# A flag-guarded general path for the second layer's four edge kinds, with peeled first trips in the load, store and layer-1 loops

A Trainium2 kernel in raw Bass, reviewed for correctness before it was run.

## The reference

~~~python
import numpy as np
import jax
import jax.numpy as jnp
def _softmax(x, axis=-1):
    return jax.nn.softmax(x, axis=axis)
def _gelu(x):
    return jax.nn.gelu(x, approximate=True)
def _silu(x):
    return jax.nn.silu(x)
def _sigmoid(x):
    return jax.nn.sigmoid(x)
def _layernorm(x, axis=-1, eps=1e-05):
    m = jnp.mean(x, axis=axis, keepdims=True)
    v = jnp.var(x, axis=axis, keepdims=True)
    return (x - m) / jnp.sqrt(v + eps)
def _scatter_add(tgt, idx, src, axis=0):
    return tgt.at[idx].add(src)
def _segment_sum(src, seg, n):
    return jax.ops.segment_sum(src, seg, n)
kernel_name = 'mk_adj_preln_d2_adj_r2_98bc9c'
def setup_inputs(seed: int=0):
    np.random.seed(seed)
    _w = jnp.asarray
    def _rec_inputs():
        import jax
        import jax.numpy as jnp
        _gk = jax.random.key(seed)
        x = -0.0002928 + 1 * jax.random.normal(jax.random.fold_in(_gk, 1), (16, 512, 128), jnp.float32)
        _w = (1.0 + jnp.arange(512, dtype=jnp.float32)) ** (-0.5)
        _w = _w / _w.mean()
        _pij = jnp.clip(0.0078125 * _w[:, None] * _w[None, :], 0.0, 1.0)
        _a = jax.random.uniform(jax.random.fold_in(_gk, 2), (16, 512, 512)) < _pij
        adj = _a.astype(jnp.int32)
        return (x, adj)
    x, adj = _rec_inputs()
    def _L0_gnn_setup():
        import jax, jax.numpy as jnp
        import numpy as np
        ALPHA = 0.2
        NEG_BIG = -9000000000000000.0
        key = jax.random.key(seed)
        k1, k2, k3, k4 = jax.random.split(key, 4)
        bs, N, Fin, Fout = (4, 2048, 128, 128)
        inp = jax.random.normal(k1, (bs, N, Fin), dtype=jnp.float32)
        adj = jax.random.randint(k2, (bs, N, N), 0, 2, dtype=jnp.int32)
        W = jax.random.normal(k3, (Fin, Fout), dtype=jnp.float32) * (1.414 / np.sqrt(Fin))
        a = jax.random.normal(k4, (2 * Fout, 1), dtype=jnp.float32) * 0.1
        return {'input': inp, 'adj': adj, 'W': W, 'a': a}
    _L0_gnn_all = _L0_gnn_setup()
    _L0_gnn_in = {k: v for k, v in _L0_gnn_all.items() if k in ('W', 'a')}
    del _L0_gnn_all
    def _L1_gnn_setup():
        import jax, jax.numpy as jnp
        import numpy as np
        B, S, D = (64, 256, 128)
        def _leaky(x):
            return jnp.where(x >= 0, x, 0.2 * x)
        key = jax.random.key(seed)
        k = jax.random.split(key, 6)
        stdv = 1.0 / np.sqrt(D)
        return {'hidden': jax.random.normal(k[0], (B, S, D), dtype=jnp.float32), 'adj': jax.random.randint(k[1], (B, S, S), 0, 5, dtype=jnp.int32), 'a0': jax.random.uniform(k[2], (D, 1), jnp.float32, -stdv, stdv), 'a1': jax.random.uniform(k[3], (D, 1), jnp.float32, -stdv, stdv), 'a2': jax.random.uniform(k[4], (D, 1), jnp.float32, -stdv, stdv), 'a3': jax.random.uniform(k[5], (D, 1), jnp.float32, -stdv, stdv), 'bias': jnp.zeros((D,), dtype=jnp.float32)}
    _L1_gnn_all = _L1_gnn_setup()
    _L1_gnn_in = {k: v for k, v in _L1_gnn_all.items() if k in ('a0', 'a1', 'a2', 'a3', 'bias')}
    del _L1_gnn_all
    return {'x': x, 'adj': adj, 'L0_gnn_W': _L0_gnn_in['W'], 'L0_gnn_a': _L0_gnn_in['a'], 'L1_gnn_a0': _L1_gnn_in['a0'], 'L1_gnn_a1': _L1_gnn_in['a1'], 'L1_gnn_a2': _L1_gnn_in['a2'], 'L1_gnn_a3': _L1_gnn_in['a3'], 'L1_gnn_bias': _L1_gnn_in['bias']}
def reference(x, adj, L0_gnn_W, L0_gnn_a, L1_gnn_a0, L1_gnn_a1, L1_gnn_a2, L1_gnn_a3, L1_gnn_bias):
    import jax
    import jax.numpy as jnp
    def _L0_gnn_ref(input, adj, W, a):
        import jax, jax.numpy as jnp
        import numpy as np
        ALPHA = 0.2
        NEG_BIG = -9000000000000000.0
        h = jnp.matmul(input, W)
        Fout = W.shape[1]
        a1 = a[:Fout, 0]
        a2 = a[Fout:, 0]
        f1 = jnp.einsum('bnf,f->bn', h, a1)
        f2 = jnp.einsum('bnf,f->bn', h, a2)
        e = jax.nn.leaky_relu(f1[:, :, None] + f2[:, None, :], negative_slope=ALPHA)
        logits = jnp.where(adj > 0, e, NEG_BIG)
        attention = jax.nn.softmax(logits, axis=1)
        h_prime = jnp.matmul(attention, h)
        return jax.nn.elu(h_prime)
    def _L1_gnn_ref(hidden, adj, a0, a1, a2, a3, bias):
        import jax, jax.numpy as jnp
        import numpy as np
        B, S, D = (64, 256, 128)
        def _leaky(x):
            return jnp.where(x >= 0, x, 0.2 * x)
        h = hidden
        def e_of(a):
            return _leaky(jnp.einsum('bid,bjd->bij', h * a[:, 0], h))
        e0, e1, e2, e3 = (e_of(a0), e_of(a1), e_of(a2), e_of(a3))
        neg_inf = jnp.float32(-jnp.finfo(e0.dtype).max)
        alpha = jnp.where(adj == 1, e0, neg_inf)
        alpha = jnp.where(adj == 2, e1, alpha)
        alpha = jnp.where(adj == 3, e2, alpha)
        alpha = jnp.where(adj == 4, e3, alpha)
        alpha = jax.nn.sigmoid(alpha)
        return jnp.einsum('bij,bjd->bid', alpha, h) + bias
    h = jnp.maximum(_layernorm(x, axis=-1), 0.0)
    x = x + _L0_gnn_ref(h, adj, L0_gnn_W, L0_gnn_a)
    h = jnp.maximum(_layernorm(x, axis=-1), 0.0)
    x = x + _L1_gnn_ref(h, adj, L1_gnn_a0, L1_gnn_a1, L1_gnn_a2, L1_gnn_a3, L1_gnn_bias)
    return x
_drawn_inputs = setup_inputs
def setup_inputs(seed=0):
    import zlib
    import numpy as np
    out = dict(_drawn_inputs(seed))
    spreads = {'L1_gnn_bias': (0.0, 0.1)}
    factors = {}
    for name, (base, spread) in spreads.items():
        noise = np.random.default_rng([zlib.crc32(name.encode()), seed]).standard_normal(out[name].shape)
        drawn = base * np.exp(spread * noise) if base else spread * noise
        out[name] = jnp.asarray(drawn.astype(out[name].dtype))
    for name, factor in factors.items():
        out[name] = (out[name] * factor).astype(out[name].dtype)
    return out
~~~

## The kernel before

This version passed the check below.

~~~python
from contextlib import ExitStack
import concourse.bass as bass
from concourse import mybir
P = 128
ALU = mybir.AluOpType
ACT = mybir.ActivationFunctionType
F32 = mybir.dt.float32
BF16 = mybir.dt.bfloat16
I32 = mybir.dt.int32
F32R = mybir.dt.float32r
AX = mybir.AxisListType
SLOPE = 0.2
EPS = 1e-5
BIG = float(2 ** 55)
OTHER_BITS = ~0x3F803F80
def at_least(value):
    return max(value, 0) if isinstance(value, int) else value
class Batch:
    def __init__(self, i, k):
        self.inside = i is not None
        self.n = k if i is None else 2 * i + k
        self.q = k % 2
        self.half = k // 2 if i is None else i + k // 2
def build(nc, x, adj, W, a, a0, a1, a2, a3, bias, out):
    B, N, D = x.shape
    C = N // P
    STAT = 6
    assert N == 4 * P and D == P and B % 2 == 0
    x_rows = x.rearrange("b (p c) d -> p b c d", c=C)
    adj_rows = adj.rearrange("b (p c) j -> p b c j", c=C)
    out_rows = out.rearrange("b (p c) d -> p b c d", c=C)
    with ExitStack() as ctx:
        def sb(name, shape, dt=F32):
            return ctx.enter_context(nc.sbuf_tensor(name, shape, dt))
        def sem(name):
            return ctx.enter_context(nc.semaphore(name))
        rows = sb("rows", [P, B, C, D])
        pen = sb("pen", [P, B, C, N], BF16)
        W_aug = sb("W_aug", [P, D])
        WT = sb("WT", [P, P])
        a_cols = sb("a_cols", [P, 2])
        wa = sb("wa", [P, 2])
        wa1_twice = sb("wa1_twice", [P, 64])
        ones_r = sb("ones_r", [64, P], F32R)
        gate = sb("gate", [P, 4])
        bias_col = sb("bias_col", [P, 1])
        ident = sb("ident", [P, P])
        ident_bf = sb("ident_bf", [P, P], BF16)
        minus_half = sb("minus_half", [P, C])
        seen = sb("seen", [P, C * N // 2], I32)
        seen_f = sb("seen_f", [P, C * N // 2], BF16)
        odd = sb("odd", [P, 1])
        flag = sb("flag", [1, 1], I32)
        stats = sb("stats", [P, C, STAT])
        mean_var = sb("mean_var", [P, 2, C, 2])
        var_eps = sb("var_eps", [P, 2, C])
        rstd = sb("rstd", [P, 2, C])
        xn = sb("xn", [P, C, D])
        h2 = sb("h2", [P, 2, C, D])
        hT = sb("hT", [P, 2, N])
        ahT = sb("ahT", [P, 2, N])
        f1_parts = sb("f1_parts", [64, N], F32R)
        f2_x4 = sb("f2_x4", [P, C])
        top = sb("top", [P, C])
        neg_top = sb("neg_top", [P, C])
        total = sb("total", [P, C])
        inv_total = sb("inv_total", [P, C])
        logit = sb("logit", [P, 2, C, N])
        prob = sb("prob", [P, 2, C, N])
        hn = sb("hn", [P, C, D])
        oexp = sb("oexp", [P, N])
        orelu = sb("orelu", [P, N])
        u = sb("u", [P, N])
        y = sb("y", [P, N])
        res = sb("res", [P, 2, C, D])
        ps = ctx.enter_context(nc.psum_tensor("ps", [P, 8, 512], F32))
        S_BANK, H_BANK, T_BANK, F_BANK, O_BANK, OT_BANK = 0, 2, 4, 5, 6, 7
        psT, psF, psO, psOT = (ps[:, n, :] for n in (T_BANK, F_BANK, O_BANK, OT_BANK))
        psOT_rows = psOT.rearrange("p (c d) -> p c d", c=C)
        dve_tick, pool_tick, sp_tick = sem("dve_tick"), sem("pool_tick"), sem("sp_tick")
        params_in = sem("params_in")
        consts = sem("consts")
        seen_clear = sem("seen_clear")
        WT_ps = sem("WT_ps")
        WT_sb = sem("WT_sb")
        wa_ps = sem("wa_ps")
        wa_sb = sem("wa_sb")
        wide_sb = sem("wide_sb")
        x_in = [sem(f"x_in{q}") for q in range(2)]
        adj_in = [sem(f"adj_in{q}") for q in range(2)]
        bn0, mv0, ve0, rstd0, xn0 = (sem(n) for n in ("bn0", "mv0", "ve0", "rstd0", "xn0"))
        xT0, hT0, f_ps, f1_high, f1_sb, f2_sb, h_ps = (sem(n) for n in (
            "xT0", "hT0", "f_ps", "f1_high", "f1_sb", "f2_sb", "h_ps"))
        watched, pen_sb = sem("watched"), sem("pen_sb")
        s_ps, relu0, leaky0, top_sb = (sem(n) for n in ("s_ps", "relu0", "leaky0", "top_sb"))
        prob0, inv_sb, hn_sb = (sem(n) for n in ("prob0", "inv_sb", "hn_sb"))
        o_ps0, elu_parts, u_sb, oT0, rows0 = (sem(n) for n in ("o_ps0", "elu_parts", "u_sb", "oT0", "rows0"))
        flag_steps, flag_ps = sem("flag_steps"), sem("flag_ps")
        bn1, mv1, ve1, rstd1, xn1, h2_sb = (sem(n) for n in ("bn1", "mv1", "ve1", "rstd1", "xn1", "h2_sb"))
        xT1, hT1, ahT1, e_ps, relu1, leaky1, prob1 = (sem(n) for n in (
            "xT1", "hT1", "ahT1", "e_ps", "relu1", "leaky1", "prob1"))
        o_ps1, y_sb, oT1, res_sb = (sem(n) for n in ("o_ps1", "y_sb", "oT1", "res_sb"))
        stored = [sem(f"stored{q}") for q in range(2)]
        block = ctx.enter_context(nc.Block())
        LEAD, TAIL = 2, 2
        def skewed(eng, step):
            first = TAIL + TAIL % 2
            last = B - LEAD - (B - LEAD) % 2
            for t in range(-LEAD, first):
                step(None, t)
            with eng.Fori(first // 2, last // 2) as i:
                for s in range(2):
                    step(i, s)
            for t in range(last, B + TAIL):
                step(None, t)
        def has(i, k):
            return i is not None or 0 <= k < B
        def batch_rows(n):
            return rows[:, n, :, :] if isinstance(n, int) else rows[:, bass.ds(n, 1), :, :].rearrange("p b c d -> p (b c) d")
        def batch_pen(n):
            return pen[:, n, :, :] if isinstance(n, int) else pen[:, bass.ds(n, 1), :, :].rearrange("p b c j -> p (b c) j")
        PARAMS = 9
        @block.sync
        def _(sp):
            with nc.allow_non_contiguous_dma(reason="one number to a partition, once"):
                sp.dma_start(W_aug[:, :], W).then_inc(params_in, 16)
                for k in range(2):
                    sp.dma_start(a_cols[:, k:k + 1], a[k * D:(k + 1) * D, :]).then_inc(params_in, 16)
                for k, g in enumerate((a0, a1, a2, a3)):
                    sp.dma_start(gate[:, k:k + 1], g).then_inc(params_in, 16)
                sp.dma_start(bias_col[:, :], bias.rearrange("(d o) -> d o", o=1)).then_inc(params_in, 16)
            with sp.Fori(0, B // 2) as i:
                for q in range(2):
                    sp.wait_ge(x_in[q], 16 * i)
                    sp.sem_inc(sp_tick, 1)
                    sp.dma_start(batch_rows(2 * i + q), x_rows[:, bass.ds(2 * i + q, 1), :, :]
                                 .rearrange("p b c d -> p (b c) d")).then_inc(x_in[q], 16)
            with sp.Fori(0, B // 2) as i:
                for q in range(2):
                    b = Batch(i, q)
                    sp.wait_ge(stored[q], 16 * i)
                    sp.sem_inc(sp_tick, 1)
                    sp.wait_ge(res_sb, b.n + 1)
                    sp.sem_inc(sp_tick, 1)
                    sp.dma_start(out_rows[:, bass.ds(b.n, 1), :, :].rearrange("p b c d -> p (b c) d"),
                                 res[:, q, :, :]).then_inc(stored[q], 16)
            for q in range(2):
                sp.wait_ge(stored[q], 16 * (B // 2))
        @block.gpsimd
        def _(pool):
            nc.gpsimd.memset(seen[:, :], 0).then_inc(seen_clear, 1)
            nc.gpsimd.memset(wa1_twice[:, :], 0.0).then_inc(seen_clear, 1)
            nc.gpsimd.memset(ones_r[:, :].bitcast(F32), 1.0).then_inc(consts, 1)
            nc.gpsimd.memset(minus_half[:, :], -0.5).then_inc(consts, 1)
            nc.gpsimd.memset(ident[:, :], 0.0).then_inc(consts, 1)
            nc.gpsimd.memset(ident_bf[:, :], 0.0).then_inc(consts, 1)
            pool.wait_ge(consts, 4)
            for t in (ident, ident_bf):
                nc.gpsimd.affine_select(out=t[:, :], in_=t[:, :], compare_op=ALU.not_equal, fill=1.0, base=0,
                                        pattern=[[-1, P]], channel_multiplier=1).then_inc(consts, 1)
            def load_adj(b):
                pool.wait_ge(adj_in[b.q], 16 * b.half)
                pool.dma_start(batch_pen(b.n), adj_rows[:, b.n, :, :] if isinstance(b.n, int) else
                               adj_rows[:, bass.ds(b.n, 1), :, :].rearrange("p b c j -> p (b c) j")
                               ).then_inc(adj_in[b.q], 16)
            def inverse_deviation(b, mv, ve, done):
                pool.wait_ge(mv, b.n + 1)
                pool.sem_inc(pool_tick, 1)
                nc.gpsimd.tensor_scalar(var_eps[:, b.q, :], mean_var[:, b.q, :, 1], EPS, None,
                                        ALU.add).then_inc(ve, 1)
                pool.wait_ge(ve, b.n + 1)
                nc.gpsimd.tensor_tensor(rstd[:, b.q, :], var_eps[:, b.q, :], minus_half[:, :],
                                        ALU.pow).then_inc(done, 1)
            def layer0(i, t):
                if has(i, t + 2):
                    load_adj(Batch(i, t + 2))
                    inverse_deviation(Batch(i, t + 2), mv0, ve0, rstd0)
            def layer1(i, t):
                if has(i, t + 2):
                    inverse_deviation(Batch(i, t + 2), mv1, ve1, rstd1)
            skewed(pool, layer0)
            skewed(pool, layer1)
        @block.vector
        def _(dve):
            def statistics(b, bn, mv, rs):
                for c in range(C):
                    last = nc.vector.bn_stats(stats[:, c, :], batch_rows(b.n)[:, c, :])
                last.then_inc(bn, 1)
                dve.wait_ge(rs, at_least(b.n - 1))
                dve.wait_ge(bn, b.n + 1)
                dve.sem_inc(dve_tick, 1)
                for c in range(C):
                    last = nc.vector.bn_aggr(mean_var[:, b.q, c, :], stats[:, c, :])
                last.then_inc(mv, 1)
            def normalise(b, rs, xT, done):
                dve.wait_ge(rs, b.n + 1)
                dve.wait_ge(xT, b.n)
                for c in range(C):
                    last = nc.vector.tensor_scalar(xn[:, c, :], batch_rows(b.n)[:, c, :], mean_var[:, b.q, c, 0:1],
                                                   rstd[:, b.q, c:c + 1], ALU.subtract, ALU.mult)
                last.then_inc(done, 1)
            dve.wait_ge(seen_clear, 2)
            dve.wait_ge(WT_ps, 1)
            nc.vector.tensor_copy(WT[:, :], psT[:, 0:P]).then_inc(WT_sb, 1)
            dve.wait_ge(wa_ps, 1)
            nc.vector.tensor_copy(wa[:, :], psF[:, 0:2]).then_inc(wa_sb, 1)
            dve.wait_ge(wa_sb, 1)
            nc.vector.tensor_copy(wa1_twice[:, 0:1], wa[:, 0:1]).then_inc(wide_sb, 1)
            nc.vector.tensor_copy(wa1_twice[:, 32:33], wa[:, 0:1]).then_inc(wide_sb, 1)
            def layer0(i, t):
                if has(i, t - 2):
                    b = Batch(i, t - 2)
                    dve.wait_ge(oT0, b.n + 1)
                    nc.vector.scalar_tensor_tensor(batch_rows(b.n), psOT_rows, -1.0, batch_rows(b.n),
                                                   ALU.add, ALU.add).then_inc(rows0, 1)
                if has(i, t - 1):
                    b = Batch(i, t - 1)
                    dve.wait_ge(prob0, C * (b.n + 1))
                    nc.vector.reciprocal(inv_total[:, :], total[:, :]).then_inc(inv_sb, 1)
                    dve.wait_ge(inv_sb, b.n + 1)
                    dve.wait_ge(h_ps, b.n + 1)
                    dve.wait_ge(o_ps0, b.n)
                    nc.vector.tensor_tensor(hn[:, :, :], ps[:, H_BANK + b.q, :].rearrange("p (c d) -> p c d", c=C),
                                            inv_total[:, :].unsqueeze(2).to_broadcast([P, C, D]),
                                            ALU.mult).then_inc(hn_sb, 1)
                for c in range(C):
                    if has(i, t):
                        b = Batch(i, t)
                        if c == 0:
                            dve.wait_ge(prob0, C * b.n)
                        dve.wait_ge(relu0, C * b.n + c + 1)
                        dve.sem_inc(dve_tick, 1)
                        nc.vector.tensor_tensor_reduce(logit[:, b.q, c, :], ps[:, S_BANK + c % 2, :],
                                                       logit[:, b.q, c, :], SLOPE, -3.0e38, ALU.add, ALU.max,
                                                       top[:, c:c + 1]).then_inc(leaky0, 1)
                    if c == 1 and has(i, t + 1):
                        b = Batch(i, t + 1)
                        normalise(b, rstd0, xT0, xn0)
                    if c == 2 and has(i, t + 1):
                        b = Batch(i, t + 1)
                        dve.wait_ge(adj_in[b.q], 16 * (b.half + 1))
                        dve.wait_ge(watched, b.n)
                        codes = batch_pen(b.n).rearrange("p c j -> p (c j)")
                        nc.vector.tensor_tensor(seen[:, :], seen[:, :], codes.bitcast(I32),
                                                ALU.bitwise_or).then_inc(watched, 1)
                if has(i, t):
                    b = Batch(i, t)
                    dve.wait_ge(leaky0, C * (b.n + 1))
                    nc.vector.tensor_scalar(neg_top[:, :], top[:, :], -1.0, None, ALU.mult).then_inc(top_sb, 1)
                if has(i, t + 1):
                    b = Batch(i, t + 1)
                    dve.wait_ge(watched, b.n + 1)
                    codes = batch_pen(b.n)
                    nc.vector.tensor_scalar(codes, codes, 0.0, -BIG, ALU.is_le, ALU.mult).then_inc(pen_sb, 1)
                if has(i, t - 1):
                    b = Batch(i, t - 1)
                    dve.wait_ge(elu_parts, b.n + 1)
                    dve.wait_ge(oT0, b.n)
                    nc.vector.scalar_tensor_tensor(u[:, :], oexp[:, :], 1.0, orelu[:, :], ALU.min,
                                                   ALU.add).then_inc(u_sb, 1)
                if has(i, t + 2):
                    b = Batch(i, t + 2)
                    dve.wait_ge(x_in[b.q], 16 * (b.half + 1))
                    statistics(b, bn0, mv0, xn0)
                if has(i, t + 1):
                    b = Batch(i, t + 1)
                    dve.wait_ge(f_ps, b.n + 1)
                    dve.wait_ge(relu0, C * b.n)
                    nc.vector.tensor_scalar(f2_x4[:, :], psT[:, 0:C], 4.0, None, ALU.mult).then_inc(f2_sb, 1)
                    dve.wait_ge(f1_high, b.n + 1)
                    nc.vector.tensor_tensor(f1_parts[32:64, :], psF[32:64, :], f1_parts[32:64, :].bitcast(F32),
                                            ALU.subtract).then_inc(f1_sb, 1)
            skewed(dve, layer0)
            dve.wait_ge(watched, B)
            nc.vector.tensor_scalar(seen[:, :], seen[:, :], OTHER_BITS, None, ALU.bitwise_and).then_inc(flag_steps, 1)
            dve.wait_ge(flag_steps, 1)
            nc.vector.tensor_scalar(seen_f[:, :], seen[:, :], 0.0, None, ALU.not_equal).then_inc(flag_steps, 1)
            dve.wait_ge(flag_steps, 2)
            nc.vector.tensor_reduce(odd[:, :], seen_f[:, :], AX.X, ALU.max).then_inc(flag_steps, 1)
            def layer1(i, t):
                if has(i, t):
                    b = Batch(i, t)
                    dve.wait_ge(xn1, b.n + 1)
                    dve.wait_ge(o_ps1, at_least(b.n - 1))
                    nc.vector.tensor_scalar(h2[:, b.q, :, :], xn[:, :, :], 0.0, None, ALU.max).then_inc(h2_sb, 1)
                if has(i, t + 1):
                    b = Batch(i, t + 1)
                    dve.wait_ge(h2_sb, b.n)
                    normalise(b, rstd1, xT1, xn1)
                if has(i, t):
                    b = Batch(i, t)
                    for pair in range(2):
                        two = slice(2 * pair, 2 * pair + 2)
                        dve.wait_ge(relu1, 2 * b.n + pair + 1)
                        nc.vector.tensor_tensor(logit[:, b.q, two, :], ps[:, S_BANK + 2 * pair:S_BANK + 2 * pair + 2, :],
                                                logit[:, b.q, two, :], ALU.add).then_inc(leaky1, 1)
                if has(i, t + 1):
                    b = Batch(i, t + 1)
                    dve.wait_ge(hT1, b.n + 1)
                    dve.wait_ge(e_ps, at_least(2 * (b.n - 1)))
                    nc.vector.tensor_scalar(ahT[:, b.q, :], psT, 0.0, gate[:, 0:1], ALU.max, ALU.mult).then_inc(ahT1, 1)
                if has(i, t + 2):
                    b = Batch(i, t + 2)
                    dve.wait_ge(rows0, b.n + 1)
                    statistics(b, bn1, mv1, xn1)
                if has(i, t - 2):
                    b = Batch(i, t - 2)
                    dve.wait_ge(oT1, b.n + 1)
                    dve.wait_ge(stored[b.q], 16 * b.half)
                    nc.vector.tensor_tensor(res[:, b.q, :, :], psOT_rows, batch_rows(b.n), ALU.add).then_inc(res_sb, 1)
            skewed(dve, layer1)
        @block.scalar
        def _(act):
            def layer0(i, t):
                if has(i, t):
                    b = Batch(i, t)
                    act.wait_ge(f2_sb, b.n + 1)
                    for c in range(C):
                        act.wait_ge(s_ps, C * b.n + c + 1)
                        nc.scalar.activation(logit[:, b.q, c, :], ps[:, S_BANK + c % 2, :], ACT.Relu,
                                             bias=f2_x4[:, c:c + 1], scale=4.0).then_inc(relu0, 1)
                    act.wait_ge(top_sb, b.n + 1)
                    act.wait_ge(hn_sb, b.n)
                    act.wait_ge(o_ps0, at_least(b.n - 1))
                for c in range(C):
                    if c == C // 2 and has(i, t + 1):
                        b = Batch(i, t + 1)
                        act.wait_ge(xT0, b.n + 1)
                        act.wait_ge(h_ps, b.n)
                        nc.scalar.activation(hT[:, 0, :], psT, ACT.Relu).then_inc(hT0, 1)
                    if has(i, t):
                        b = Batch(i, t)
                        nc.scalar.activation(prob[:, b.q, c, :], logit[:, b.q, c, :], ACT.Exp, bias=neg_top[:, c:c + 1],
                                             accum_out=total[:, c:c + 1]).then_inc(prob0, 1)
                if has(i, t - 1):
                    b = Batch(i, t - 1)
                    act.wait_ge(o_ps0, b.n + 1)
                    act.wait_ge(u_sb, b.n)
                    nc.scalar.activation(oexp[:, :], psO, ACT.Exp)
                    nc.scalar.activation(orelu[:, :], psO, ACT.Relu).then_inc(elu_parts, 1)
                if has(i, t + 1):
                    b = Batch(i, t + 1)
                    act.wait_ge(f_ps, b.n + 1)
                    act.wait_ge(s_ps, C * b.n)
                    nc.scalar.activation(f1_parts[:, :], psF[0:64, :], ACT.Copy).then_inc(f1_high, 1)
            skewed(act, layer0)
            def layer1(i, t):
                for pair in range(2):
                    if has(i, t):
                        b = Batch(i, t)
                        two = slice(2 * pair, 2 * pair + 2)
                        act.wait_ge(prob1, at_least(2 * (b.n - 2) + pair + 1))
                        act.wait_ge(e_ps, 2 * b.n + pair + 1)
                        nc.scalar.activation(logit[:, b.q, two, :], ps[:, S_BANK + 2 * pair:S_BANK + 2 * pair + 2, :],
                                             ACT.Relu, scale=4.0).then_inc(relu1, 1)
                for pair in range(2):
                    if has(i, t):
                        b = Batch(i, t)
                        two = slice(2 * pair, 2 * pair + 2)
                        act.wait_ge(leaky1, 2 * b.n + pair + 1)
                        act.wait_ge(o_ps1, at_least(b.n - 1))
                        nc.scalar.activation(prob[:, b.q, two, :], logit[:, b.q, two, :], ACT.Sigmoid,
                                             scale=SLOPE).then_inc(prob1, 1)
                    if pair == 0 and has(i, t + 1):
                        b = Batch(i, t + 1)
                        act.wait_ge(xT1, b.n + 1)
                        act.wait_ge(e_ps, at_least(2 * (b.n - 1)))
                        nc.scalar.activation(hT[:, b.q, :], psT, ACT.Relu).then_inc(hT1, 1)
                if has(i, t - 1):
                    b = Batch(i, t - 1)
                    act.wait_ge(o_ps1, b.n + 1)
                    act.wait_ge(oT1, b.n)
                    nc.scalar.activation(y[:, :], psO, ACT.Identity, bias=bias_col[:, 0:1]).then_inc(y_sb, 1)
            act.wait_ge(params_in, 16 * (PARAMS - 1))
            skewed(act, layer1)
        @block.tensor
        def _(pe):
            pe.wait_ge(params_in, 16 * (PARAMS - 1))
            pe.wait_ge(consts, 6)
            nc.tensor.transpose(psT[:, 0:P], W_aug[:, :], ident[:, :]).then_inc(WT_ps, 1)
            pe.wait_ge(WT_sb, 1)
            nc.tensor.matmul(psF[:, 0:2], WT[:, :], a_cols[:, :], start=True, stop=True).then_inc(wa_ps, 1)
            pe.wait_ge(wide_sb, 2)
            def transpose_rows(dst, src, done):
                for c in range(C):
                    last = nc.tensor.transpose(dst[:, c * P:(c + 1) * P], src[:, c * P:(c + 1) * P], ident[:, :])
                last.then_inc(done, 1)
            def penalise(bank, b, cj):
                for ci in range(C):
                    last = nc.tensor.matmul(ps[:, bank, ci * P:(ci + 1) * P],
                                            batch_pen(b.n)[:, ci, cj:N:C], ident_bf[:, :],
                                            start=False, stop=ci == C - 1, skip_group_check=True)
                return last
            def arguments(b, c):
                bank = S_BANK + c % 2
                if c == 0:
                    pe.wait_ge(f1_sb, b.n + 1)
                    pe.wait_ge(pen_sb, b.n + 1)
                pe.wait_ge(leaky0, at_least(C * b.n + c - 1))
                nc.tensor.matmul(ps[:, bank, :], ones_r[:, :], f1_parts[:, :], start=True, stop=False,
                                 skip_group_check=True)
                penalise(bank, b, c).then_inc(s_ps, 1)
            def layer0(i, t):
                for c in range(C):
                    if has(i, t):
                        arguments(Batch(i, t), c)
                    if c and has(i, t - 1):
                        b = Batch(i, t - 1)
                        if c == 1:
                            pe.wait_ge(hn_sb, b.n + 1)
                            pe.wait_ge(elu_parts, b.n)
                        for k in ([c - 1] if c < C - 1 else [c - 1, c]):
                            last = nc.tensor.matmul(psO, hn[:, k, :], prob[:, b.q, k, :], start=(k == 0),
                                                    stop=(k == C - 1), skip_group_check=True)
                        if c == C - 1:
                            last.then_inc(o_ps0, 1)
                if has(i, t + 1):
                    b = Batch(i, t + 1)
                    pe.wait_ge(xn0, b.n + 1)
                    pe.wait_ge(f2_sb, b.n)
                    transpose_rows(psT, xn[:, :, :].rearrange("p c d -> p (c d)"), xT0)
                    pe.wait_ge(hT0, b.n + 1)
                    pe.wait_ge(f1_sb, b.n)
                    nc.tensor.matmul(psF[0:64, :], wa1_twice[:, :], hT[:, 0, :], start=True, stop=True)
                    for c in range(C):
                        last = nc.tensor.matmul(psT[:, c:c + 1], hT[:, 0, c * P:(c + 1) * P], wa[:, 1:2],
                                                start=True, stop=True)
                    last.then_inc(f_ps, 1)
                    pe.wait_ge(hn_sb, at_least(b.n - 1))
                    for c in range(C):
                        last = nc.tensor.matmul(ps[:, H_BANK + b.q, c * D:(c + 1) * D], hT[:, 0, c * P:(c + 1) * P],
                                                W_aug[:, :], start=True, stop=True)
                    last.then_inc(h_ps, 1)
                if has(i, t - 1):
                    b = Batch(i, t - 1)
                    pe.wait_ge(u_sb, b.n + 1)
                    pe.wait_ge(rows0, b.n)
                    transpose_rows(psOT, u, oT0)
            skewed(pe, layer0)
            def products(b, pair):
                if pair == 0:
                    pe.wait_ge(hT1, b.n + 1)
                    pe.wait_ge(ahT1, b.n + 1)
                pe.wait_ge(leaky1, at_least(2 * b.n + pair - 1))
                for c in (2 * pair, 2 * pair + 1):
                    nc.tensor.matmul(ps[:, S_BANK + c, :], ahT[:, b.q, c * P:(c + 1) * P], hT[:, b.q, :],
                                     start=True, stop=False, skip_group_check=True)
                    last = penalise(S_BANK + c, b, c)
                last.then_inc(e_ps, 1)
            def layer1(i, t):
                if has(i, t):
                    products(Batch(i, t), 0)
                if has(i, t + 1):
                    b = Batch(i, t + 1)
                    pe.wait_ge(xn1, b.n + 1)
                    pe.wait_ge(hT1, b.n)
                    pe.wait_ge(ahT1, b.n)
                    transpose_rows(psT, xn[:, :, :].rearrange("p c d -> p (c d)"), xT1)
                if has(i, t):
                    products(Batch(i, t), 1)
                if has(i, t - 2):
                    b = Batch(i, t - 2)
                    pe.wait_ge(y_sb, b.n + 1)
                    pe.wait_ge(res_sb, b.n)
                    transpose_rows(psOT, y, oT1)
                if has(i, t - 1):
                    b = Batch(i, t - 1)
                    pe.wait_ge(h2_sb, b.n + 1)
                    pe.wait_ge(prob1, 2 * (b.n + 1))
                    pe.wait_ge(y_sb, b.n)
                    for c in range(C):
                        last = nc.tensor.matmul(psO, h2[:, b.q, c, :], prob[:, b.q, c, :], start=(c == 0),
                                                stop=(c == C - 1))
                    last.then_inc(o_ps1, 1)
            pe.wait_ge(rows0, B)
            skewed(pe, layer1)
_INS = ['x', 'adj', 'L0_gnn_W', 'L0_gnn_a', 'L1_gnn_a0', 'L1_gnn_a1', 'L1_gnn_a2', 'L1_gnn_a3', 'L1_gnn_bias']
_OUTS = [((16, 512, 128), 'float32')]
def kernel(**inputs):
    import numpy as _np
    import concourse.bacc as _bacc
    from concourse import mybir as _mybir
    from concourse.bass_utils import run_bass_kernel_spmd as _run
    nc = _bacc.Bacc("TRN2", target_bir_lowering=False, num_devices=1)
    arrays, args = {}, []
    for name in _INS:
        a = _np.ascontiguousarray(inputs[name])
        arrays[f"in_{name}_dram"] = a
        args.append(nc.dram_tensor(f"in_{name}_dram", a.shape, _mybir.dt.from_np(a.dtype), kind="ExternalInput").ap())
    for i, (shape, dtype) in enumerate(_OUTS):
        dt = _mybir.dt.from_np(_np.dtype(dtype))
        args.append(nc.dram_tensor(f"out_{i}_dram", shape, dt, kind="ExternalOutput").ap())
    build(nc, *args)
    r = _run(nc, [arrays], core_ids=[0])
    got = tuple(r.results[0][f"out_{i}_dram"] for i in range(len(_OUTS)))
    return got[0]
~~~

## The change

The fast second layer handles only adjacency codes 0 and 1. This version reduces the bits already gathered in `seen` to one integer `flag`, which every engine loads and branches on. If another code was seen, a serial path recomputes layer 1 batch by batch for all four kinds, accumulates the four products in `psO` and overwrites the output. The first trips of the x loads, the stores and the layer-1 pipeline are peeled so that waits inside those loops start above zero, and the parameter and constant counts are brought up to date.

~~~diff
--- before.py
+++ after.py
@@ -40,8 +40,9 @@
         WT = sb("WT", [P, P])
         a_cols = sb("a_cols", [P, 2])
         wa = sb("wa", [P, 2])
         wa1_twice = sb("wa1_twice", [P, 64])
+        ones = sb("ones", [P, 1])
         ones_r = sb("ones_r", [64, P], F32R)
         gate = sb("gate", [P, 4])
         bias_col = sb("bias_col", [P, 1])
         ident = sb("ident", [P, P])
@@ -100,12 +101,18 @@
         xT1, hT1, ahT1, e_ps, relu1, leaky1, prob1 = (sem(n) for n in (
             "xT1", "hT1", "ahT1", "e_ps", "relu1", "leaky1", "prob1"))
         o_ps1, y_sb, oT1, res_sb = (sem(n) for n in ("o_ps1", "y_sb", "oT1", "res_sb"))
         stored = [sem(f"stored{q}") for q in range(2)]
+        flag_sb = sem("flag_sb")
+        g_turn, g_adj, g_bn, g_mv, g_ve, g_rstd, g_xn, g_h2 = (sem(n) for n in (
+            "g_turn", "g_adj", "g_bn", "g_mv", "g_ve", "g_rstd", "g_xn", "g_h2"))
+        g_xT, g_hT, g_pen, g_ahT, g_e, g_relu, g_leaky, g_prob = (sem(n) for n in (
+            "g_xT", "g_hT", "g_pen", "g_ahT", "g_e", "g_relu", "g_leaky", "g_prob"))
+        g_o, g_y, g_oT, g_res, g_stored = (sem(n) for n in ("g_o", "g_y", "g_oT", "g_res", "g_stored"))
+        g_codes, g_pens = pen[:, 0, :, :], [pen[:, 1 + k, :, :] for k in range(4)]
         block = ctx.enter_context(nc.Block())
         LEAD, TAIL = 2, 2
-        def skewed(eng, step):
-            first = TAIL + TAIL % 2
+        def skewed(eng, step, first):
             last = B - LEAD - (B - LEAD) % 2
             for t in range(-LEAD, first):
                 step(None, t)
             with eng.Fori(first // 2, last // 2) as i:
@@ -118,9 +125,12 @@
         def batch_rows(n):
             return rows[:, n, :, :] if isinstance(n, int) else rows[:, bass.ds(n, 1), :, :].rearrange("p b c d -> p (b c) d")
         def batch_pen(n):
             return pen[:, n, :, :] if isinstance(n, int) else pen[:, bass.ds(n, 1), :, :].rearrange("p b c j -> p (b c) j")
-        PARAMS = 9
+        def dram_batch(t, n):
+            return t[:, n, :, :] if isinstance(n, int) else t[:, bass.ds(n, 1), :, :].rearrange("p b c d -> p (b c) d")
+        PARAMS = 8
+        KINDS = 4
         @block.sync
         def _(sp):
             with nc.allow_non_contiguous_dma(reason="one number to a partition, once"):
                 sp.dma_start(W_aug[:, :], W).then_inc(params_in, 16)
@@ -128,42 +138,56 @@
                     sp.dma_start(a_cols[:, k:k + 1], a[k * D:(k + 1) * D, :]).then_inc(params_in, 16)
                 for k, g in enumerate((a0, a1, a2, a3)):
                     sp.dma_start(gate[:, k:k + 1], g).then_inc(params_in, 16)
                 sp.dma_start(bias_col[:, :], bias.rearrange("(d o) -> d o", o=1)).then_inc(params_in, 16)
-            with sp.Fori(0, B // 2) as i:
+            def load_x(b):
+                sp.dma_start(batch_rows(b.n), dram_batch(x_rows, b.n)).then_inc(x_in[b.q], 16)
+            def store(b):
+                sp.wait_ge(res_sb, b.n + 1)
+                sp.sem_inc(sp_tick, 1)
+                sp.dma_start(dram_batch(out_rows, b.n), res[:, b.q, :, :]).then_inc(stored[b.q], 16)
+            for q in range(2):
+                load_x(Batch(None, q))
+            with sp.Fori(1, B // 2) as i:
                 for q in range(2):
                     sp.wait_ge(x_in[q], 16 * i)
                     sp.sem_inc(sp_tick, 1)
-                    sp.dma_start(batch_rows(2 * i + q), x_rows[:, bass.ds(2 * i + q, 1), :, :]
-                                 .rearrange("p b c d -> p (b c) d")).then_inc(x_in[q], 16)
-            with sp.Fori(0, B // 2) as i:
+                    load_x(Batch(i, q))
+            for q in range(2):
+                store(Batch(None, q))
+            with sp.Fori(1, B // 2) as i:
                 for q in range(2):
-                    b = Batch(i, q)
                     sp.wait_ge(stored[q], 16 * i)
                     sp.sem_inc(sp_tick, 1)
-                    sp.wait_ge(res_sb, b.n + 1)
-                    sp.sem_inc(sp_tick, 1)
-                    sp.dma_start(out_rows[:, bass.ds(b.n, 1), :, :].rearrange("p b c d -> p (b c) d"),
-                                 res[:, q, :, :]).then_inc(stored[q], 16)
+                    store(Batch(i, q))
             for q in range(2):
                 sp.wait_ge(stored[q], 16 * (B // 2))
+            sp.wait_ge(flag_sb, 1)
+            with sp.If(sp.value_load(flag[0:1, 0:1], min_val=0, max_val=1) > 0):
+                sp.sem_inc(g_turn, 1)
+                with sp.Fori(0, B) as n:
+                    sp.wait_ge(g_res, n + 1)
+                    sp.sem_inc(sp_tick, 1)
+                    sp.dma_start(dram_batch(out_rows, n), res[:, 0, :, :]).then_inc(g_stored, 16)
+                    sp.wait_ge(g_stored, 16 * n + 16)
+                    sp.sem_inc(g_turn, 1)
+            sp.end_ifs()
         @block.gpsimd
         def _(pool):
             nc.gpsimd.memset(seen[:, :], 0).then_inc(seen_clear, 1)
             nc.gpsimd.memset(wa1_twice[:, :], 0.0).then_inc(seen_clear, 1)
+            nc.gpsimd.memset(ones[:, :], 1.0).then_inc(consts, 1)
             nc.gpsimd.memset(ones_r[:, :].bitcast(F32), 1.0).then_inc(consts, 1)
             nc.gpsimd.memset(minus_half[:, :], -0.5).then_inc(consts, 1)
             nc.gpsimd.memset(ident[:, :], 0.0).then_inc(consts, 1)
             nc.gpsimd.memset(ident_bf[:, :], 0.0).then_inc(consts, 1)
-            pool.wait_ge(consts, 4)
+            pool.wait_ge(consts, 5)
             for t in (ident, ident_bf):
                 nc.gpsimd.affine_select(out=t[:, :], in_=t[:, :], compare_op=ALU.not_equal, fill=1.0, base=0,
                                         pattern=[[-1, P]], channel_multiplier=1).then_inc(consts, 1)
             def load_adj(b):
                 pool.wait_ge(adj_in[b.q], 16 * b.half)
-                pool.dma_start(batch_pen(b.n), adj_rows[:, b.n, :, :] if isinstance(b.n, int) else
-                               adj_rows[:, bass.ds(b.n, 1), :, :].rearrange("p b c j -> p (b c) j")
-                               ).then_inc(adj_in[b.q], 16)
+                pool.dma_start(batch_pen(b.n), dram_batch(adj_rows, b.n)).then_inc(adj_in[b.q], 16)
             def inverse_deviation(b, mv, ve, done):
                 pool.wait_ge(mv, b.n + 1)
                 pool.sem_inc(pool_tick, 1)
                 nc.gpsimd.tensor_scalar(var_eps[:, b.q, :], mean_var[:, b.q, :, 1], EPS, None,
@@ -177,10 +201,22 @@
                     inverse_deviation(Batch(i, t + 2), mv0, ve0, rstd0)
             def layer1(i, t):
                 if has(i, t + 2):
                     inverse_deviation(Batch(i, t + 2), mv1, ve1, rstd1)
-            skewed(pool, layer0)
-            skewed(pool, layer1)
+            skewed(pool, layer0, 2)
+            skewed(pool, layer1, 4)
+            pool.wait_ge(flag_sb, 1)
+            with pool.If(pool.value_load(flag[0:1, 0:1], min_val=0, max_val=1) > 0):
+                with pool.Fori(0, B) as n:
+                    pool.wait_ge(g_turn, n + 1)
+                    pool.sem_inc(pool_tick, 1)
+                    pool.dma_start(g_codes, dram_batch(adj_rows, n)).then_inc(g_adj, 16)
+                    pool.wait_ge(g_mv, n + 1)
+                    pool.sem_inc(pool_tick, 1)
+                    nc.gpsimd.tensor_scalar(var_eps[:, 0, :], mean_var[:, 0, :, 1], EPS, None, ALU.add).then_inc(g_ve, 1)
+                    pool.wait_ge(g_ve, n + 1)
+                    nc.gpsimd.tensor_tensor(rstd[:, 0, :], var_eps[:, 0, :], minus_half[:, :], ALU.pow).then_inc(g_rstd, 1)
+            pool.end_ifs()
         @block.vector
         def _(dve):
             def statistics(b, bn, mv, rs):
                 for c in range(C):
@@ -269,9 +305,9 @@
                     nc.vector.tensor_scalar(f2_x4[:, :], psT[:, 0:C], 4.0, None, ALU.mult).then_inc(f2_sb, 1)
                     dve.wait_ge(f1_high, b.n + 1)
                     nc.vector.tensor_tensor(f1_parts[32:64, :], psF[32:64, :], f1_parts[32:64, :].bitcast(F32),
                                             ALU.subtract).then_inc(f1_sb, 1)
-            skewed(dve, layer0)
+            skewed(dve, layer0, 2)
             dve.wait_ge(watched, B)
             nc.vector.tensor_scalar(seen[:, :], seen[:, :], OTHER_BITS, None, ALU.bitwise_and).then_inc(flag_steps, 1)
             dve.wait_ge(flag_steps, 1)
             nc.vector.tensor_scalar(seen_f[:, :], seen[:, :], 0.0, None, ALU.not_equal).then_inc(flag_steps, 1)
@@ -307,9 +343,44 @@
                     b = Batch(i, t - 2)
                     dve.wait_ge(oT1, b.n + 1)
                     dve.wait_ge(stored[b.q], 16 * b.half)
                     nc.vector.tensor_tensor(res[:, b.q, :, :], psOT_rows, batch_rows(b.n), ALU.add).then_inc(res_sb, 1)
-            skewed(dve, layer1)
+            skewed(dve, layer1, 4)
+            dve.wait_ge(flag_ps, 1)
+            nc.vector.tensor_scalar(flag[:, :], psF[0:1, 0:1], 1.0, None, ALU.min).then_inc(flag_sb, 1)
+            dve.wait_ge(flag_sb, 1)
+            with dve.If(dve.value_load(flag[0:1, 0:1], min_val=0, max_val=1) > 0):
+                with dve.Fori(0, B) as n:
+                    dve.wait_ge(g_turn, n + 1)
+                    for c in range(C):
+                        last = nc.vector.bn_stats(stats[:, c, :], batch_rows(n)[:, c, :])
+                    last.then_inc(g_bn, 1)
+                    dve.wait_ge(g_bn, n + 1)
+                    dve.sem_inc(dve_tick, 1)
+                    for c in range(C):
+                        last = nc.vector.bn_aggr(mean_var[:, 0, c, :], stats[:, c, :])
+                    last.then_inc(g_mv, 1)
+                    dve.wait_ge(g_rstd, n + 1)
+                    for c in range(C):
+                        last = nc.vector.tensor_scalar(xn[:, c, :], batch_rows(n)[:, c, :], mean_var[:, 0, c, 0:1],
+                                                       rstd[:, 0, c:c + 1], ALU.subtract, ALU.mult)
+                    last.then_inc(g_xn, 1)
+                    dve.wait_ge(g_xn, n + 1)
+                    nc.vector.tensor_scalar(h2[:, 0, :, :], xn[:, :, :], 0.0, None, ALU.max).then_inc(g_h2, 1)
+                    dve.wait_ge(g_adj, 16 * n + 16)
+                    for k in range(KINDS):
+                        last = nc.vector.tensor_scalar(g_pens[k], g_codes, float(k + 1), -BIG, ALU.not_equal, ALU.mult)
+                    last.then_inc(g_pen, 1)
+                    dve.wait_ge(g_hT, n + 1)
+                    for k in range(KINDS):
+                        nc.vector.tensor_scalar(ahT[:, 0, :], psT, 0.0, gate[:, k:k + 1], ALU.max,
+                                                ALU.mult).then_inc(g_ahT, 1)
+                        dve.wait_ge(g_relu, KINDS * n + k + 1)
+                        nc.vector.tensor_tensor(logit[:, 0, :, :], ps[:, S_BANK:S_BANK + C, :], logit[:, 0, :, :],
+                                                ALU.add).then_inc(g_leaky, 1)
+                    dve.wait_ge(g_oT, n + 1)
+                    nc.vector.tensor_tensor(res[:, 0, :, :], psOT_rows, batch_rows(n), ALU.add).then_inc(g_res, 1)
+            dve.end_ifs()
         @block.scalar
         def _(act):
             def layer0(i, t):
                 if has(i, t):
@@ -342,9 +413,9 @@
                     b = Batch(i, t + 1)
                     act.wait_ge(f_ps, b.n + 1)
                     act.wait_ge(s_ps, C * b.n)
                     nc.scalar.activation(f1_parts[:, :], psF[0:64, :], ACT.Copy).then_inc(f1_high, 1)
-            skewed(act, layer0)
+            skewed(act, layer0, 2)
             def layer1(i, t):
                 for pair in range(2):
                     if has(i, t):
                         b = Batch(i, t)
@@ -370,26 +441,41 @@
                     b = Batch(i, t - 1)
                     act.wait_ge(o_ps1, b.n + 1)
                     act.wait_ge(oT1, b.n)
                     nc.scalar.activation(y[:, :], psO, ACT.Identity, bias=bias_col[:, 0:1]).then_inc(y_sb, 1)
-            act.wait_ge(params_in, 16 * (PARAMS - 1))
-            skewed(act, layer1)
+            act.wait_ge(params_in, 16 * PARAMS)
+            skewed(act, layer1, 4)
+            act.wait_ge(flag_sb, 1)
+            with act.If(act.value_load(flag[0:1, 0:1], min_val=0, max_val=1) > 0):
+                with act.Fori(0, B) as n:
+                    act.wait_ge(g_xT, n + 1)
+                    nc.scalar.activation(hT[:, 0, :], psT, ACT.Relu).then_inc(g_hT, 1)
+                    for k in range(KINDS):
+                        act.wait_ge(g_e, KINDS * n + k + 1)
+                        nc.scalar.activation(logit[:, 0, :, :], ps[:, S_BANK:S_BANK + C, :], ACT.Relu,
+                                             scale=4.0).then_inc(g_relu, 1)
+                        act.wait_ge(g_leaky, KINDS * n + k + 1)
+                        nc.scalar.activation(prob[:, k % 2, :, :], logit[:, 0, :, :], ACT.Sigmoid,
+                                             scale=SLOPE).then_inc(g_prob, 1)
+                    act.wait_ge(g_o, n + 1)
+                    nc.scalar.activation(y[:, :], psO, ACT.Identity, bias=bias_col[:, 0:1]).then_inc(g_y, 1)
+            act.end_ifs()
         @block.tensor
         def _(pe):
-            pe.wait_ge(params_in, 16 * (PARAMS - 1))
-            pe.wait_ge(consts, 6)
+            pe.wait_ge(params_in, 16 * PARAMS)
+            pe.wait_ge(consts, 7)
             nc.tensor.transpose(psT[:, 0:P], W_aug[:, :], ident[:, :]).then_inc(WT_ps, 1)
             pe.wait_ge(WT_sb, 1)
             nc.tensor.matmul(psF[:, 0:2], WT[:, :], a_cols[:, :], start=True, stop=True).then_inc(wa_ps, 1)
             pe.wait_ge(wide_sb, 2)
             def transpose_rows(dst, src, done):
                 for c in range(C):
                     last = nc.tensor.transpose(dst[:, c * P:(c + 1) * P], src[:, c * P:(c + 1) * P], ident[:, :])
                 last.then_inc(done, 1)
-            def penalise(bank, b, cj):
+            def penalise(bank, penalty, cj):
                 for ci in range(C):
                     last = nc.tensor.matmul(ps[:, bank, ci * P:(ci + 1) * P],
-                                            batch_pen(b.n)[:, ci, cj:N:C], ident_bf[:, :],
+                                            penalty[:, ci, cj:N:C], ident_bf[:, :],
                                             start=False, stop=ci == C - 1, skip_group_check=True)
                 return last
             def arguments(b, c):
                 bank = S_BANK + c % 2
@@ -398,9 +484,9 @@
                     pe.wait_ge(pen_sb, b.n + 1)
                 pe.wait_ge(leaky0, at_least(C * b.n + c - 1))
                 nc.tensor.matmul(ps[:, bank, :], ones_r[:, :], f1_parts[:, :], start=True, stop=False,
                                  skip_group_check=True)
-                penalise(bank, b, c).then_inc(s_ps, 1)
+                penalise(bank, batch_pen(b.n), c).then_inc(s_ps, 1)
             def layer0(i, t):
                 for c in range(C):
                     if has(i, t):
                         arguments(Batch(i, t), c)
@@ -435,18 +521,18 @@
                     b = Batch(i, t - 1)
                     pe.wait_ge(u_sb, b.n + 1)
                     pe.wait_ge(rows0, b.n)
                     transpose_rows(psOT, u, oT0)
-            skewed(pe, layer0)
+            skewed(pe, layer0, 2)
             def products(b, pair):
                 if pair == 0:
                     pe.wait_ge(hT1, b.n + 1)
                     pe.wait_ge(ahT1, b.n + 1)
                 pe.wait_ge(leaky1, at_least(2 * b.n + pair - 1))
                 for c in (2 * pair, 2 * pair + 1):
                     nc.tensor.matmul(ps[:, S_BANK + c, :], ahT[:, b.q, c * P:(c + 1) * P], hT[:, b.q, :],
                                      start=True, stop=False, skip_group_check=True)
-                    last = penalise(S_BANK + c, b, c)
+                    last = penalise(S_BANK + c, batch_pen(b.n), c)
                 last.then_inc(e_ps, 1)
             def layer1(i, t):
                 if has(i, t):
                     products(Batch(i, t), 0)
@@ -472,9 +558,33 @@
                         last = nc.tensor.matmul(psO, h2[:, b.q, c, :], prob[:, b.q, c, :], start=(c == 0),
                                                 stop=(c == C - 1))
                     last.then_inc(o_ps1, 1)
             pe.wait_ge(rows0, B)
-            skewed(pe, layer1)
+            pe.wait_ge(flag_steps, 3)
+            nc.tensor.matmul(psF[0:1, 0:1], odd[:, :], ones[:, :], start=True, stop=True).then_inc(flag_ps, 1)
+            skewed(pe, layer1, 4)
+            pe.wait_ge(flag_sb, 1)
+            with pe.If(pe.value_load(flag[0:1, 0:1], min_val=0, max_val=1) > 0):
+                with pe.Fori(0, B) as n:
+                    pe.wait_ge(g_xn, n + 1)
+                    transpose_rows(psT, xn[:, :, :].rearrange("p c d -> p (c d)"), g_xT)
+                    pe.wait_ge(g_pen, n + 1)
+                    pe.wait_ge(g_h2, n + 1)
+                    for k in range(KINDS):
+                        pe.wait_ge(g_ahT, KINDS * n + k + 1)
+                        for c in range(C):
+                            nc.tensor.matmul(ps[:, S_BANK + c, :], ahT[:, 0, c * P:(c + 1) * P], hT[:, 0, :],
+                                             start=True, stop=False, skip_group_check=True)
+                            last = penalise(S_BANK + c, g_pens[k], c)
+                        last.then_inc(g_e, 1)
+                        pe.wait_ge(g_prob, KINDS * n + k + 1)
+                        for c in range(C):
+                            last = nc.tensor.matmul(psO, h2[:, 0, c, :], prob[:, k % 2, c, :], start=(k == c == 0),
+                                                    stop=(k == KINDS - 1 and c == C - 1), skip_group_check=True)
+                    last.then_inc(g_o, 1)
+                    pe.wait_ge(g_y, n + 1)
+                    transpose_rows(psOT, y, g_oT)
+            pe.end_ifs()
 _INS = ['x', 'adj', 'L0_gnn_W', 'L0_gnn_a', 'L1_gnn_a0', 'L1_gnn_a1', 'L1_gnn_a2', 'L1_gnn_a3', 'L1_gnn_bias']
 _OUTS = [((16, 512, 128), 'float32')]
 def kernel(**inputs):
     import numpy as _np
~~~

## The check

The check is the build for the chip, then a run in the instruction-level simulator with its race detector on. The run must end, and the outputs must be finite and agree with the reference within bounds. The ways it can end:

A. it passes
B. a data race: two accesses to the same memory (SBUF, PSUM or DRAM) that nothing orders, a PSUM bank conflict among them
C. a semaphore race: a wait that different increments can meet, or an increment or clear that is not ordered with a wait and can change what the wait sees
D. deadlock or hang: instructions wait on each other for ever, whether the build finds the cycle, the simulator stops, or the run times out
E. NaN or inf turns up in an output or on the way
F. wrong values: finite, but they differ from the reference by more than the check allows
G. a read of memory that was never written or still holds another tile's data, or an access out of bounds
H. the build refuses the kernel: no space, an operand or instruction that the hardware rules do not allow, or a check of the builder such as low-precision accumulation
I. the chip stops the program with an error

## The review, before the run

**Which path runs.** The drawn `adj` holds only 0 and 1, so `seen` holds bits of 0x3F803F80 and the mask `OTHER_BITS` should leave zero. The previous version computed `odd` but never consumed it, so its passing says nothing about that value. If the integer immediate were rounded through fp32, one surviving bit would set the flag. The guarded path therefore has to be sound as well.

**Flag chain.** PE waits `flag_steps` at 3, the number of DVE increments, before `matmul(psF[0:1, 0:1], odd, ones, ...)`.
- Bank 5's last readers are ACT (`f1_high`) and DVE (`f1_sb`). PE already saw `f1_sb` at 16 in `arguments`, and that DVE op had waited for `f1_high`.
- Layer 1 uses banks 0–3, 4, 6 and 7, so bank 5 stays untouched until DVE reads it after `flag_ps`.
- The sum lies in 0..128 and `ALU.min` 1.0 bounds it to 0..1, matching `min_val=0, max_val=1`.
- All five engines, DVE included, wait `flag_sb` at 1 before `value_load`.
- No cycle: `flag_steps` needs only layer 0, and SP's final `stored` waits do not need the flag.

**Counts.**
- Parameters: 1 + 2 + 4 + 1 = 8 DMAs, and the waits are 16 * 8 = 128, as before.
- `consts`: five memsets, Pool waits 5, two selects, PE waits 7. `ones` is covered by this.
- Semaphores: 62 + 22 = 84, below the 256 on the core, of which some are reserved.
- SBUF grows by one column on a total near 165 KiB.

**Peeled loops.** Layer 1 now runs t = -2..3 unrolled, `Fori(2, 7)` for t = 4..13, then 14..17.
- Each batch 0..15 is still visited once for every offset.
- At t = 4 the oldest batch is 2, so `stored` waits for 16 * 1. This is correct.
- Layer 0 keeps `first` = 2.
- SP issues loads 0 and 1 unguarded, then waits `x_in[q]` at 16 * i from i = 1. The dropped waits were for 0.
- Stores follow the same shape and end at 128 per parity.

**Guarded path, if taken.**
- `g_turn` serialises trips: SP increments it once, then after each `g_stored` of 16n + 16.
- Trip n's store follows `g_res`, which follows `g_oT`, `g_y` and `g_o`. So `stats`, `mean_var`, `xn`, `h2`, `g_codes`, `g_pens`, `psT`, `psOT` and `res` are idle before reuse.
- `rows` still holds the layer-0 result.
- Within a trip, each of `g_ahT`, `g_e`, `g_relu`, `g_leaky` and `g_prob` rises by four, against waits of 4n + k + 1.
- Banks 0–3: ACT reads after `g_e`, DVE after `g_relu`, and PE rewrites after `g_prob` and the next `g_ahT`. No two engines meet in a bank.
- `psT`: DVE waits `g_hT`, so ACT has finished reading it.
- `ahT` is rewritten only after `g_relu`, hence after the matmuls reading it. `logit` is rewritten only after `g_e` of k + 1, which PE issues after `g_prob` of k.
- `prob[:, k % 2]` is reused two kinds later, after PE has consumed it in order.
- `psO` starts once with `start=(k == c == 0)`. Nothing else writes bank 6 before `g_o`, so the written-bits rule of the Trainium skill's "PSUM — Partial Sum Buffer" page is kept.
- `not_equal` times -2^55 drives the sigmoid to 0 for the other kinds, and code 0 contributes nothing. This matches the reference.

**Shapes.** The fp32 matmul has K=128, M=1, N=1. The four-bank read has 2048 elements, under the 4K PSUM limit for ScalarE on the skill's "ScalarE: Activation LUTs" page. Loop operands reuse forms the earlier version already built.

**Least trusted.** `value_load`, `If` and `end_ifs` on all five engines are new here. The earlier code gives no evidence that the builder accepts this form, with a `Fori` nested inside. The waits before the loads are plain constants and the operand is a written int32 word, so no fault is visible.

Chances: A 87%, B 2%, C 2%, D 2%, E 0.5%, F 1.5%, G 1%, H 3.5%, I 0.5%.

Forecast: A.

## The result

The version passed the check.

## Which parts matter

Each of these was run through the same check:

- the change without its part at lines 132 to 153 (from `with sp.Fori(0, B // 2) as i:`) of the kernel before: deadlocked ("DeadlockException: Deadlock detected! / simulate(): machine quiescent with 19 timeline(s) still parked — deadlock: /   core 0 I-113: parked on SemWait { wait: SyncWait { sync_type: semaphore, id: 159, ant_name: Some("res_sb"), wait_mode: sem_ge_reg, wait_value: None, wait_reg: Some("SP_tmp_110") }, receive_overhead_ns: 0 }")

## Why

**The `consts` count, the place a run reaches.** The run with lines 132 to 153 left out deadlocked. Counting from line 132 through the sync block, line 153 is the `ones_r` memset. The span therefore holds the SP loops, SP's guarded tail and the new `nc.gpsimd.memset(ones[:, :], 1.0).then_inc(consts, 1)` inserted just before that line.

Without that memset, four memsets raise `consts`, while `pool.wait_ge(consts, 5)` follows them. The next increments, from the two `affine_select` calls, come after that wait on the same engine, so Pool waits for ever. PE's first work sits behind `pe.wait_ge(consts, 7)`, DVE's behind `dve.wait_ge(WT_ps, 1)`, and nothing reaches `res_sb`.

SP needs only its own loads and parks in the store loop. That matches the message: `res_sb`, with the value in a register, as in the restored `Fori(0, B // 2)`. A missing SP tail would not explain this stop, because all 16 `res_sb` increments precede the DVE's branch. The attribution rests on the line count; the memset was not removed alone.

In the full version the counts agree: five memsets and two selects give 7. Had Pool still waited for 4, no wait would have ordered the second select after the `ident_bf` memset (not run).

**The flag.** PE waits `pe.wait_ge(flag_steps, 3)`, the DVE's three steps. It then multiplies `odd` by `ones` into bank 5, which layer 1 leaves alone. DVE waits `flag_ps`, clamps with `ALU.min`, and every engine waits `flag_sb` before `value_load`. The builder accepted the `If` with a nested `Fori` on all five engines.

**Entry to the guarded path.** SP raises `g_turn` only after `sp.wait_ge(stored[q], 16 * (B // 2))` for both parities. Those stores follow all sixteen `res_sb` increments. Layer 1 has then finished with `pen`, `xn`, `res` and the banks, and each output row's first store has landed before its second. For `g_codes`, an alias of `pen[:, 0, :, :]`, and for the banks, `flag_sb` already gives that order, since DVE waits `oT1` at 16 before it writes the flag. What the `stored` waits add is that the first stores have finished with `res` and with the output rows (no run leaves them out).

**Inside the guarded path.** Each kind goes round one chain:
- `g_ahT` to PE and `g_e` to ACT;
- `g_relu` to DVE and `g_leaky` to ACT;
- `g_prob` back to PE.

Four increments a trip meet waits of `KINDS * n + k + 1`. `start=(k == c == 0)` opens `psO` once. A start on each kind would have discarded the earlier kinds' sums.

**Peeled loops.** At t = 4 the tail batch is 2, its `half` is 1, and the `stored` wait is 16, which batch 0's store supplies. The version before passed with loops from 0 and `first` = 2, so its counts did not need the peel; the peel was not run apart from the rest.

**Not settled.** No run shows which way the branch went. With codes 0 and 1, `seen` holds only bits that `OTHER_BITS` clears, so the guarded path was probably skipped. Its order and arithmetic then rest on reading alone.

## On a chip

The Trainium skill's "ScalarE: Activation LUTs" page says that activation results come from piecewise cubics that are not fp32-exact, so the agreement of values on the chip has still to be measured. Nothing shown runs `value_load` and `If` on a chip, and no run shown establishes that the guarded path was executed anywhere.

## The review in hindsight

The forecast was right. The step that the run with lines left out bears on is the count: "`consts`: five memsets, Pool waits 5, two selects, PE waits 7. `ones` is covered by this." The run with lines left out is best explained by exactly that sum falling one short.

The review was also right that the earlier pass says nothing about `odd`, and it named the new control flow as least trusted; the build accepted it.

One gap is real. For the guarded path it wrote that "SP increments it once" and then ordered each trip after the one before. It never said what holds the first trip back from layer 1. For `pen` and the banks the answer is `flag_sb`, which DVE raises only after its wait for `oT1` at 16. For `res` and the two stores to the same output rows it is the pair of `stored` waits that stand before SP's `g_turn` increment.

## What to carry to other kernels

When a change adds one more producer to a counting semaphore, recount every wait on it together with the increments, including increments that stand behind one of those waits. Here Pool waits for 5 before it can supply increments six and seven, and a run that by line count lacked one of the five ended in a deadlock. Read a deadlock report upstream: the parked SP named `res_sb`, while the shortage, by the same line count, lay in the setup code. A pass on inputs that leave a branch untaken shows that the code inside it builds, not that it runs correctly.
